# Edge-lookup stage of the GNN kernel: DVE product and reduce per whole chunk instead of per bank, with one PSUM tensor and recounted pick semaphores

A Trainium2 kernel in raw Bass, reviewed for correctness before it was run.

## The reference

~~~python
import numpy as np
import jax
import jax.numpy as jnp
def _softmax(x, axis=-1):
    return jax.nn.softmax(x, axis=axis)
def _gelu(x):
    return jax.nn.gelu(x, approximate=True)
def _silu(x):
    return jax.nn.silu(x)
def _sigmoid(x):
    return jax.nn.sigmoid(x)
def _layernorm(x, axis=-1, eps=1e-05):
    m = jnp.mean(x, axis=axis, keepdims=True)
    v = jnp.var(x, axis=axis, keepdims=True)
    return (x - m) / jnp.sqrt(v + eps)
def _scatter_add(tgt, idx, src, axis=0):
    return tgt.at[idx].add(src)
def _segment_sum(src, seg, n):
    return jax.ops.segment_sum(src, seg, n)
kernel_name = 'mk_gnn_resnorm_d4_gnn_r8_a07692'
def setup_inputs(seed: int=0):
    np.random.seed(seed)
    _w = jnp.asarray
    def _rec_inputs():
        import jax
        import jax.numpy as jnp
        _gk = jax.random.key(seed)
        x = -0.000202 + 1 * jax.random.normal(jax.random.fold_in(_gk, 1), (6250, 64), jnp.float32)
        _s = jax.random.randint(jax.random.fold_in(_gk, 2), (100000,), 0, 6250, jnp.int32)
        _d = jax.random.randint(jax.random.fold_in(_gk, 3), (100000,), 0, 6250, jnp.int32)
        _loop = jnp.arange(6250, dtype=jnp.int32)
        src = jnp.concatenate([_s, _d, _loop])
        dst = jnp.concatenate([_d, _s, _loop])
        _o = jnp.argsort(dst, stable=True)
        src = src[_o]
        dst = dst[_o]
        edge_type_8 = jax.random.randint(jax.random.fold_in(_gk, 14), (206250,), 0, 8, jnp.int32)
        edge_weight = jax.random.uniform(jax.random.fold_in(_gk, 15), (206250,), jnp.float32, 0.0, 0.999999)
        return (x, src, dst, edge_type_8, edge_weight)
    x, src, dst, edge_type_8, edge_weight = _rec_inputs()
    def _L0_gnn_setup():
        import jax, jax.numpy as jnp
        import numpy as np
        N_NODES = 12500
        N_EDGES = 125000
        HIDDEN = 64
        N_LAYERS = 4
        EPS = 1e-05
        def _rmsnorm(v, w, b):
            inv = jax.lax.rsqrt(jnp.mean(v * v, axis=-1, keepdims=True) + EPS)
            return w * (v * inv) + b
        key = jax.random.key(seed)
        ks = jax.random.split(key, 8)
        lim = 1.0 / np.sqrt(HIDDEN)
        lim_a = 1.0 / np.sqrt(2 * HIDDEN)
        return {'x': jax.random.normal(ks[0], (N_NODES, HIDDEN), jnp.float32), 'e': jax.random.randint(ks[1], (N_EDGES, 2), 0, N_NODES, jnp.int32), 'conv_W': jax.random.uniform(ks[2], (N_LAYERS, HIDDEN, HIDDEN), jnp.float32, -lim, lim), 'conv_b': jax.random.uniform(ks[3], (N_LAYERS, HIDDEN), jnp.float32, -lim, lim), 'att_W': jax.random.uniform(ks[4], (N_LAYERS, 1, 2 * HIDDEN), jnp.float32, -lim_a, lim_a), 'conv_nw': jnp.ones((N_LAYERS, HIDDEN), jnp.float32), 'conv_nb': jnp.zeros((N_LAYERS, HIDDEN), jnp.float32), 'hid_W': jax.random.uniform(ks[5], (N_LAYERS, HIDDEN, HIDDEN), jnp.float32, -lim, lim), 'hid_b': jax.random.uniform(ks[6], (N_LAYERS, HIDDEN), jnp.float32, -lim, lim), 'hid_nw': jnp.ones((N_LAYERS, HIDDEN), jnp.float32), 'hid_nb': jnp.zeros((N_LAYERS, HIDDEN), jnp.float32)}
    _L0_gnn_all = _L0_gnn_setup()
    _L0_gnn_in = {k: v for k, v in _L0_gnn_all.items() if k in ('conv_W', 'conv_b', 'att_W', 'conv_nw', 'conv_nb', 'hid_W', 'hid_b', 'hid_nw', 'hid_nb')}
    del _L0_gnn_all
    def _L1_gnn_setup():
        import jax, jax.numpy as jnp
        import numpy as np
        N_NODES = 6250
        N_EDGES = 100000
        F = 64
        N_ETYPES = 8
        key = jax.random.key(seed)
        ks = jax.random.split(key, 8)
        nfeat = jax.random.normal(ks[0], (N_NODES, F), dtype=jnp.float32)
        src = jax.random.randint(ks[1], (N_EDGES,), 0, N_NODES)
        dst = jax.random.randint(ks[2], (N_EDGES,), 0, N_NODES)
        etype = jax.random.randint(ks[3], (N_EDGES,), 0, N_ETYPES)
        scale = 1.0 / np.sqrt(F)
        head_w = jax.random.normal(ks[4], (F,), dtype=jnp.float32) * scale
        tail_w = jax.random.normal(ks[5], (F,), dtype=jnp.float32) * scale
        head_b = jnp.zeros((1,), dtype=jnp.float32)
        tail_b = jnp.zeros((1,), dtype=jnp.float32)
        rel_w = jax.random.normal(ks[6], (N_ETYPES,), dtype=jnp.float32) * scale
        return {'nfeat': nfeat, 'src': src, 'dst': dst, 'etype': etype, 'head_w': head_w, 'head_b': head_b, 'tail_w': tail_w, 'tail_b': tail_b, 'rel_w': rel_w}
    _L1_gnn_all = _L1_gnn_setup()
    _L1_gnn_in = {k: v for k, v in _L1_gnn_all.items() if k in ('head_w', 'head_b', 'tail_w', 'tail_b', 'rel_w')}
    del _L1_gnn_all
    def _L2_gnn_setup():
        import jax, jax.numpy as jnp
        import numpy as np
        N_NODES = 12500
        N_EDGES = 125000
        D = 64
        def _graph_conv(h, src, dst, n, W_root, W_rel, b):
            agg = jax.ops.segment_sum(h[src], dst, num_segments=n)
            return h @ W_root.T + agg @ W_rel.T + b
        key = jax.random.key(seed)
        ks = jax.random.split(key, 8)
        s = 1.0 / np.sqrt(D)
        x = jax.random.normal(ks[0], (N_NODES, D), dtype=jnp.float32)
        edge_index = jax.random.randint(ks[1], (2, N_EDGES), 0, N_NODES, dtype=jnp.int64)
        W1_root = jax.random.uniform(ks[2], (D, D), jnp.float32, -s, s)
        W1_rel = jax.random.uniform(ks[3], (D, D), jnp.float32, -s, s)
        b1 = jax.random.uniform(ks[4], (D,), jnp.float32, -s, s)
        W2_root = jax.random.uniform(ks[5], (D, D), jnp.float32, -s, s)
        W2_rel = jax.random.uniform(ks[6], (D, D), jnp.float32, -s, s)
        b2 = jax.random.uniform(ks[7], (D,), jnp.float32, -s, s)
        return {'x': x, 'edge_index': edge_index, 'dropout': 0, 'W1_root': W1_root, 'W1_rel': W1_rel, 'b1': b1, 'W2_root': W2_root, 'W2_rel': W2_rel, 'b2': b2}
    _L2_gnn_all = _L2_gnn_setup()
    _L2_gnn_in = {k: v for k, v in _L2_gnn_all.items() if k in ('W1_root', 'W1_rel', 'b1', 'W2_root', 'W2_rel', 'b2')}
    del _L2_gnn_all
    def _L3_gnn_setup():
        import jax, jax.numpy as jnp
        import numpy as np
        N_NODES = 6250
        N_EDGES = 200000
        N_FEAT = 64
        key = jax.random.key(seed)
        k1, k2, k3 = jax.random.split(key, 3)
        x = jax.random.normal(k1, (N_NODES, N_FEAT), dtype=jnp.float32)
        edge_index = jax.random.randint(k2, (2, N_EDGES), 0, N_NODES, dtype=jnp.int64)
        edge_weights = jax.random.uniform(k3, (N_EDGES,), dtype=jnp.float32)
        return {'x': x, 'edge_index': edge_index, 'edge_weights': edge_weights}
    _L3_gnn_all = _L3_gnn_setup()
    _L3_gnn_in = {k: v for k, v in _L3_gnn_all.items() if k in ()}
    del _L3_gnn_all
    return {'x': x, 'src': src, 'dst': dst, 'edge_type_8': edge_type_8, 'edge_weight': edge_weight, 'L0_gnn_conv_W': _L0_gnn_in['conv_W'], 'L0_gnn_conv_b': _L0_gnn_in['conv_b'], 'L0_gnn_att_W': _L0_gnn_in['att_W'], 'L0_gnn_conv_nw': _L0_gnn_in['conv_nw'], 'L0_gnn_conv_nb': _L0_gnn_in['conv_nb'], 'L0_gnn_hid_W': _L0_gnn_in['hid_W'], 'L0_gnn_hid_b': _L0_gnn_in['hid_b'], 'L0_gnn_hid_nw': _L0_gnn_in['hid_nw'], 'L0_gnn_hid_nb': _L0_gnn_in['hid_nb'], 'L1_gnn_head_w': _L1_gnn_in['head_w'], 'L1_gnn_head_b': _L1_gnn_in['head_b'], 'L1_gnn_tail_w': _L1_gnn_in['tail_w'], 'L1_gnn_tail_b': _L1_gnn_in['tail_b'], 'L1_gnn_rel_w': _L1_gnn_in['rel_w'], 'L2_gnn_W1_root': _L2_gnn_in['W1_root'], 'L2_gnn_W1_rel': _L2_gnn_in['W1_rel'], 'L2_gnn_b1': _L2_gnn_in['b1'], 'L2_gnn_W2_root': _L2_gnn_in['W2_root'], 'L2_gnn_W2_rel': _L2_gnn_in['W2_rel'], 'L2_gnn_b2': _L2_gnn_in['b2']}
def reference(x, src, dst, edge_type_8, edge_weight, L0_gnn_conv_W, L0_gnn_conv_b, L0_gnn_att_W, L0_gnn_conv_nw, L0_gnn_conv_nb, L0_gnn_hid_W, L0_gnn_hid_b, L0_gnn_hid_nw, L0_gnn_hid_nb, L1_gnn_head_w, L1_gnn_head_b, L1_gnn_tail_w, L1_gnn_tail_b, L1_gnn_rel_w, L2_gnn_W1_root, L2_gnn_W1_rel, L2_gnn_b1, L2_gnn_W2_root, L2_gnn_W2_rel, L2_gnn_b2):
    import jax
    import jax.numpy as jnp
    def _L0_gnn_ref(x, e, conv_W, conv_b, att_W, conv_nw, conv_nb, hid_W, hid_b, hid_nw, hid_nb):
        import jax, jax.numpy as jnp
        import numpy as np
        N_NODES = 12500
        N_EDGES = 125000
        HIDDEN = 64
        N_LAYERS = 4
        EPS = 1e-05
        def _rmsnorm(v, w, b):
            inv = jax.lax.rsqrt(jnp.mean(v * v, axis=-1, keepdims=True) + EPS)
            return w * (v * inv) + b
        n_nodes = x.shape[0]
        src, dst = (e[:, 0], e[:, 1])
        def scan_fn(x, p):
            W, b, Wa, nw, nb, hW, hb, hnw, hnb = p
            m = x[src] @ W.T + b
            s = x[dst] @ W.T + b
            logit = m @ Wa[:, :HIDDEN].T + s @ Wa[:, HIDDEN:].T
            a = jnp.exp(jax.nn.leaky_relu(logit, negative_slope=0.2))
            _msum = jax.ops.segment_sum(a * m, dst, num_segments=n_nodes)
            n = jax.ops.segment_sum(a, dst, num_segments=n_nodes)
            h = jax.nn.relu(x / jnp.where(n == 0.0, 1.0, n))
            x = _rmsnorm(h + x, nw, nb)
            y = jax.nn.relu(x @ hW.T + hb)
            x = _rmsnorm(x + y, hnw, hnb)
            return (x, None)
        out, _ = jax.lax.scan(scan_fn, x, (conv_W, conv_b, att_W, conv_nw, conv_nb, hid_W, hid_b, hid_nw, hid_nb))
        return out
    def _L1_gnn_ref(nfeat, src, dst, etype, head_w, head_b, tail_w, tail_b, rel_w):
        import jax, jax.numpy as jnp
        import numpy as np
        N_NODES = 6250
        N_EDGES = 100000
        F = 64
        N_ETYPES = 8
        n = nfeat.shape[0]
        el = nfeat @ head_w + head_b[0]
        er = nfeat @ tail_w + tail_b[0]
        e = el[src] + er[dst] + rel_w[etype]
        e_max = jax.ops.segment_max(e, dst, num_segments=n)
        e_exp = jnp.exp(e - e_max[dst])
        denom = jax.ops.segment_sum(e_exp, dst, num_segments=n)
        a = e_exp / denom[dst]
        out = jax.ops.segment_sum(a[:, None] * nfeat[src], dst, num_segments=n)
        return out
    def _L2_gnn_ref(x, edge_index, dropout, W1_root, W1_rel, b1, W2_root, W2_rel, b2):
        import jax, jax.numpy as jnp
        import numpy as np
        N_NODES = 12500
        N_EDGES = 125000
        D = 64
        def _graph_conv(h, src, dst, n, W_root, W_rel, b):
            agg = jax.ops.segment_sum(h[src], dst, num_segments=n)
            return h @ W_root.T + agg @ W_rel.T + b
        n = x.shape[0]
        src, dst = (edge_index[0], edge_index[1])
        h = jax.nn.relu(_graph_conv(x, src, dst, n, W1_root, W1_rel, b1))
        out = jax.nn.relu(_graph_conv(h, src, dst, n, W2_root, W2_rel, b2))
        return out
    def _L3_gnn_ref(x, edge_index, edge_weights):
        import jax, jax.numpy as jnp
        import numpy as np
        N_NODES = 6250
        N_EDGES = 200000
        N_FEAT = 64
        src = edge_index[0]
        tgt = edge_index[1]
        messages = x[src] * edge_weights[:, None]
        out = jax.ops.segment_sum(messages, tgt, num_segments=x.shape[0])
        return out
    edge_index = jnp.stack([src, dst])
    edge_index_t = jnp.stack([src, dst], axis=1)
    x = _layernorm(x + _L0_gnn_ref(x, edge_index_t, L0_gnn_conv_W, L0_gnn_conv_b, L0_gnn_att_W, L0_gnn_conv_nw, L0_gnn_conv_nb, L0_gnn_hid_W, L0_gnn_hid_b, L0_gnn_hid_nw, L0_gnn_hid_nb), axis=-1)
    x = _layernorm(x + _L1_gnn_ref(x, src, dst, edge_type_8, L1_gnn_head_w, L1_gnn_head_b, L1_gnn_tail_w, L1_gnn_tail_b, L1_gnn_rel_w), axis=-1)
    x = _layernorm(x + _L2_gnn_ref(x, edge_index, 0, L2_gnn_W1_root, L2_gnn_W1_rel, L2_gnn_b1, L2_gnn_W2_root, L2_gnn_W2_rel, L2_gnn_b2), axis=-1)
    x = _layernorm(x + _L3_gnn_ref(x, edge_index, edge_weight), axis=-1)
    return x
_drawn_inputs = setup_inputs
def setup_inputs(seed=0):
    import zlib
    import numpy as np
    out = dict(_drawn_inputs(seed))
    spreads = {'L0_gnn_conv_nw': (1.0, 0.2),
     'L0_gnn_conv_nb': (0.0, 0.1),
     'L0_gnn_hid_nw': (1.0, 0.2),
     'L0_gnn_hid_nb': (0.0, 0.1)}
    factors = {'edge_weight': 200.0,
     'L0_gnn_conv_W': 54.914,
     'L0_gnn_conv_b': 200.0,
     'L0_gnn_att_W': 31.843,
     'L1_gnn_tail_w': 200.0,
     'L1_gnn_rel_w': 188.032,
     'L2_gnn_W1_root': 2.776,
     'L2_gnn_b1': 7.602,
     'L2_gnn_b2': 64.0}
    for name, (base, spread) in spreads.items():
        noise = np.random.default_rng([zlib.crc32(name.encode()), seed]).standard_normal(out[name].shape)
        drawn = base * np.exp(spread * noise) if base else spread * noise
        out[name] = jnp.asarray(drawn.astype(out[name].dtype))
    for name, factor in factors.items():
        out[name] = (out[name] * factor).astype(out[name].dtype)
    return out
~~~

## The kernel before

This version passed the check below.

Parts that the change does not touch are left out, as marked.

~~~python
from contextlib import ExitStack
import concourse.bass as bass
from concourse import mybir
F32 = mybir.dt.float32
BF16 = mybir.dt.bfloat16
U8 = mybir.dt.uint8
FP8 = mybir.dt.float8e4
I32 = mybir.dt.int32
ALU = mybir.AluOpType
ACT = mybir.ActivationFunctionType
AX = mybir.AxisListType.X
P = 128
N = 6250
F = 64
E = 206250
NB = -(-N // P)
NP = NB * P
LAST = N - (NB - 1) * P
TT = -(-E // P)
TF = 1620
EP = P * TF
LAYERS = 4
NTYPES = 8
CH = 30
NCH = TF // CH
PB = 10
NBK = CH // PB
TC = 108
TR = 124
NR = TT // TR
GR = 4
NQ = 13
AHEAD = 4
WR = 6
RING = NQ * GR
PR = GR // 2
PRING = NQ * PR
NPAIR = TT // 2
GIT = TT // RING
WIN = 2 * P
FMAX = 3.4028234e38
ONE_FP8 = 56.0
TOP = 87.0
CAP = 1.0e38
SATURATED = 6.0e37
LEAST = 1.0e-37
TINY = 1.1754944e-38
DVE_HIGH = 43
ROOF = 3.0e19
EPS = 1e-5
ALL = [(0, NB)]
PARTS = [(0, 12), (12, 24), (24, 36), (36, NB)]
FAR = 1000000
DOWN = 2.0 ** -20
assert TT % RING == 0 and TF % CH == 0 and NR * TR == TT and TF % TC == 0 and NCH % 2 == 0
def gnn(nc, x_in, src, dst, etype, eweight, conv_W, conv_b, att_W, conv_nw, conv_nb, hid_W, hid_b, hid_nw, hid_nb,
        head_w, head_b, tail_w, tail_b, rel_w, W1_root, W1_rel, b1, W2_root, W2_rel, b2, out):
    with ExitStack() as ctx:
        def sb(name, shape, dt=F32):
            return ctx.enter_context(nc.sbuf_tensor(name, shape, dt))
        def sem(name):
            return ctx.enter_context(nc.semaphore(name))
        def dram(name, shape, dt=F32):
            return nc.dram_tensor(name, shape, dt, kind="Internal").ap()
# ... lines 65 to 68 left out
        low_rows = dram("low_rows", (TF, P), U8)
        onehots = dram("onehots", (NCH, P, CH * P), U8)
        heads_d = dram("heads_d", (EP, 1))
        scans_d = dram("scans_d", (EP, 1))
        rowptr_d = dram("rowptr_d", (NP + 16,))
        srcT_d = dram("srcT_d", (P, TT), I32)
        relT_d = dram("relT_d", (P, TT))
        wT_d = dram("wT_d", (P, TT))
        base_d = dram("base_d", (1, TT), I32)
        x_d = [dram(f"x_d{u}", (NP, F)) for u in range(4)]
        rel_d = dram("rel_d", (P, TF))
        pads = [(src_pad, src), (dst_pad, dst), (ety_pad, etype), (ew_pad, eweight)]
        arena = sb("arena", [P, 19845])
        X = sb("X", [P, NB, F])
        V = sb("V", [P, NB, F])
        xT = sb("xT", [P, NP])
        flats = sb("flats", [P, 2, TF])
        cont = sb("cont", [P, TF])
        reset = sb("reset", [P, TF])
        ohb = sb("ohb", [P, 2, CH * P], U8)
        bcast = sb("bcast", [P, 2, CH * P], U8)
        picked = sb("picked", [P, 2, PB, NB])
        ident = sb("ident", [P, P])
        iota_row = sb("iota_row", [P, WIN])
        iota_col = sb("iota_col", [P, 1])
        node_id = sb("node_id", [P, NB])
        ones_row = sb("ones_row", [1, P])
        starts = sb("starts", [P, NB], I32)
        ends = sb("ends", [P, NB], I32)
        pqs = sb("pqs", [P, NB, 2])
        table = sb("table", [P, 3, NB], BF16)
        rest = sb("rest", [P, 2, NB])
        spread = sb("spread", [P, NB])
        gath = sb("gath", [P, NB])
        small = sb("small", [P, 6, NB])
        lastc = sb("lastc", [P, 1])
        row_a = sb("row_a", [1, P])
        row_b = sb("row_b", [1, P + 1])
        rowc = sb("rowc", [1, 3, P])
        carry = sb("carry", [P, 1])
        norms = sb("norms", [P, 4, LAYERS, F])
        relw = sb("relw", [P, NTYPES])
        epsb = sb("epsb", [P, 2])
# ... lines 112 to 125 left out
        VF = V[:, :, :].rearrange("p j f -> p (j f)")
        SQ = flats[:, :, :].rearrange("p a t -> p (a t)")[:, 0:NB * F].rearrange("p (j f) -> p j f", f=F)
# ... lines 128 to 130 left out
        def view(at, n, dt=F32):
            v = arena[:, at:at + n]
            return v if dt == F32 else v.bitcast(dt)
        at = 0
        srcFi = view(0, TF, I32)
        dstFi = view(TF, TF, I32)
        lowF = view(2 * TF, TF)
        etyF = view(3 * TF, TF, I32)
        at = 4 * TF
        base_bc = view(at, TT); at += TT
        rows = [view(at + i * NR * P, NR * P) for i in range(3)]; at += 3 * NR * P
        dstT = view(at, TT); at += TT
        srcT = view(at, TT, I32); at += TT
        wT0 = view(at, TT); at += TT
        base_i = arena[0:1, 0:TT].bitcast(I32)
        assert at <= 19845
        oha = arena[:, :].bitcast(U8)[:, 0:TF * NB].rearrange("p (t a) -> p t a", a=NB)
        acc = arena[0:F, 0:NP + WIN]
        at = NP + WIN
        onewin = arena[:, at:at + WR * GR * WIN].rearrange("p (r w) -> p r w", r=WR * GR); at += WR * GR * WIN
        rowbuf = arena[:, at:at + RING * F].rearrange("p (r f) -> p r f", r=RING); at += RING * F
        g_rel = view(at, TT); at += TT
        g_w = view(at, TT); at += TT
        assert at <= 19845
        g_src = cont[:, 0:TT].bitcast(I32)
        g_base = reset[0:1, 0:TT].bitcast(I32)
        exr = VF[:, 0:NR * P]
        dstrows = xT[:, 0:NB * P].bitcast(I32)
        pb = [ctx.enter_context(nc.psum_tensor(f"bank{i}", [P, 512], F32)) for i in range(8)]
        tb = [pb[6], pb[7]]
        memz = sem("memz"); padz = sem("padz"); padded = sem("padded"); loaded = sem("loaded")
        consts = sem("consts"); identz = sem("identz")
        low_ready = sem("low_ready"); low_psum = sem("low_psum"); low_copied = sem("low_copied")
        low_stored = sem("low_stored")
        rows_ready = sem("rows_ready"); tr_psum = sem("tr_psum"); tr_copied = sem("tr_copied")
        w_psum = sem("w_psum"); w_copied = sem("w_copied")
        bb_psum = sem("bb_psum"); bb_copied = sem("bb_copied")
        tile_row = sem("tile_row"); drows = sem("drows"); rp_ready = sem("rp_ready"); rp_psum = sem("rp_psum")
        rp_copied = sem("rp_copied"); rp_stored = sem("rp_stored"); rp_loaded = sem("rp_loaded")
        en_psum = sem("en_psum"); idx_ready_n = sem("idx_ready_n")
        tile_saved = sem("tile_saved"); rel_ready = sem("rel_ready"); basei_ready = sem("basei_ready")
        bc_loaded = [sem("bc_loaded0"), sem("bc_loaded1")]
        oh_made = sem("oh_made"); oh_saved = [sem("oh_saved0"), sem("oh_saved1")]
        x_ready = sem("x_ready"); xt_psum = sem("xt_psum"); xt_copied = sem("xt_copied")
        pq_psum = sem("pq_psum"); table_ready = sem("table_ready"); spread_ready = sem("spread_ready")
        heads_done = sem("heads_done"); heads_loaded = sem("heads_loaded"); heads_zero = sem("heads_zero")
        oh_loaded = [sem("oh_loaded0"), sem("oh_loaded1")]
        pick_psum = sem("pick_psum"); pick_read = sem("pick_read"); pick_mul = sem("pick_mul")
        last_ready = sem("last_ready"); row_psum = sem("row_psum"); crow_ready = sem("crow_ready")
        col_psum = sem("col_psum")
# ... lines 181 to 193 left out
        NXG = -(-NB // 4)
        NMG = -(-NB // 8)
        ENDS_PER = 16 * NB
        NLOAD = 29
# ... lines 198 to 202 left out
        def _(sp):
# ... lines 204 to 240 left out
            for tile, pad in zip(rows, (dst_pad, src_pad, ew_pad)):
                v = pad[0:TT * P].rearrange("(c r e) -> r c e", r=TR, e=P)
                dstv = tile[0:TR, :].rearrange("r (c e) -> r c e", e=P)
                sp.dma_start(dstv if pad is ew_pad else dstv.bitcast(I32), v).then_inc(tile_row, 16)
            for c in range(TF // TC):
                sp.wait_ge(low_copied, c + 1)
# ... lines 247 to 251 left out
            with sp.Fori(1, NCH // 2) as i:
                for h in range(2):
                    sp.wait_ge(oh_made, i * 2 + (h - 1))
                    sp.sem_inc(sp_ok, 1)
                    sp.dma_start(onehots[bass.ds(i * 2 + (h - 2), 1)].rearrange("a p e -> (a p) e"), ohb[:, h, :]).then_inc(oh_saved[h], 16)
                    sp.dma_start(bcast[:, h, :], lows[bass.ds(i * 2 + h, 1), :].rearrange("a e -> (a e)").partition_broadcast(P)).then_inc(bc_loaded[h], 16)
            for h in range(2):
                sp.wait_ge(oh_made, NCH - 1 + h)
                sp.dma_start(onehots[NCH - 2 + h], ohb[:, h, :]).then_inc(oh_saved[h], 16)
            sp.wait_ge(rp_copied, 1)
            sp.dma_start(rowptr_d[0:NP].rearrange("(j p) -> j p", p=P), picked[0:NB, 0, :, :].rearrange("j a b -> j (a b)")[:, 0:P]).then_inc(rp_stored, 16)
            sp.dma_start(rowptr_d[NP:NP + 1].unsqueeze(0), ones_row[0:1, 0:1]).then_inc(rp_stored, 16)
            sp.wait_ge(rp_stored, 32)
            sp.dma_start(picked[0:NB, 1, :, :].rearrange("j a b -> j (a b)")[:, 0:P], rowptr_d[1:NP + 1].rearrange("(j p) -> j p", p=P)).then_inc(rp_loaded, 16)
            sp.wait_ge(rel_ready, 1)
            sp.wait_ge(tr_copied, 8)
            sp.wait_ge(w_copied, 4)
            sp.dma_start(relT_d, dstT).then_inc(tile_saved, 16)
            sp.dma_start(srcT_d, srcT).then_inc(tile_saved, 16)
            sp.dma_start(wT_d, wT0).then_inc(tile_saved, 16)
            sp.dma_start(base_d, base_i).then_inc(tile_saved, 16)
            sp.wait_ge(rel_w_ready, 1)
            sp.dma_start(rel_d, reset[:, :]).then_inc(tile_saved, 16)
            sp.wait_ge(heads_zero, 1)
            sp.dma_start(heads_d.rearrange("(p t) a -> p (t a)", t=TF), zF).then_inc(heads_loaded, 16)
            def pick_loads(k):
                for h in range(2):
                    if k == 0:
                        sp.wait_ge(oh_saved[h], 16 * (NCH // 2))
                    else:
                        sp.wait_ge(pick_psum, k * NCH * NBK - (1 - h) * NBK)
                    sp.dma_start(ohb[:, h, :], onehots[h]).then_inc(oh_loaded[h], 16)
                with sp.Fori(1, NCH // 2) as i:
                    for h in range(2):
                        sp.wait_ge(pick_psum, i * (2 * NBK) + (k * NCH * NBK - (1 - h) * NBK))
                        sp.sem_inc(sp_ok, 1)
                        sp.dma_start(ohb[:, h, :], onehots[bass.ds(i * 2 + h, 1)].rearrange("a p e -> (a p) e")).then_inc(oh_loaded[h], 16)
            def heads_in(n):
                sp.wait_ge(heads_done, ENDS_PER * (n + 1))
                sp.dma_start(zF, heads_d.rearrange("(p t) a -> p (t a)", t=TF)).then_inc(heads_loaded, 16)
            def scan_out(n, tile):
                sp.wait_ge(scan_ready, n + 1)
                sp.dma_start(scans_d.rearrange("(p t) a -> p (t a)", t=TF), tile).then_inc(scan_stored, 16)
            for k in range(LAYERS):
                pick_loads(k)
                heads_in(k)
                scan_out(k, zF)
            whole, tail = node_dram(x_in)
            sp.wait_ge(x_ready, 2 * LAYERS + 1)
            sp.dma_start(V[:, 0:NB - 1, :], whole).then_inc(x_back, 16)
            sp.dma_start(V[0:LAST, NB - 1, :], tail).then_inc(x_back, 16)
            sp.wait_ge(x_ready, 2 * LAYERS + 2)
            sp.dma_start(relF, rel_d).then_inc(x_back, 16)
            pick_loads(LAYERS)
            heads_in(LAYERS)
            scan_out(LAYERS, zF)
            heads_in(LAYERS + 1)
            scan_out(LAYERS + 1, peF)
            sp.wait_ge(scan_stored, 16 * (LAYERS + 2))
            sp.wait_ge(arena_free, 1)
# ... lines 312 to 331 left out
        def _(pool):
            nc.gpsimd.iota(iota_row[:, :], pattern=[[1, WIN]], base=0, channel_multiplier=0,
                           allow_small_or_imprecise_dtypes=True).then_inc(consts, 1)
            nc.gpsimd.iota(iota_col[:, :], pattern=[[0, 1]], base=0, channel_multiplier=1,
                           allow_small_or_imprecise_dtypes=True).then_inc(consts, 1)
            nc.gpsimd.iota(node_id[:, :], pattern=[[P, NB]], base=0, channel_multiplier=1,
                           allow_small_or_imprecise_dtypes=True).then_inc(consts, 1)
            pool.wait_ge(rp_ready, 1)
            for j in range(NB):
                nc.gpsimd.indirect_dma_start(out=dstrows[:, j * P:(j + 1) * P], out_offset=None,
                                             in_=dst_pad.rearrange("(t e) -> t e", e=P),
                                             in_offset=bass.IndirectOffsetOnAxis(ap=starts[:, j:j + 1], axis=0)).then_inc(drows, 16)
            pool.wait_ge(mask_free, 1)
            for a in range(DVE_HIGH, NB):
                nc.gpsimd.tensor_scalar(oha[:, :, a], peF, float(a), None, ALU.is_equal).then_inc(pool_masked, 1)
            def scatter_heads(n):
                pool.wait_ge(spread_ready, n + 1)
                pool.wait_ge(heads_loaded, 16 * (n + 1))
                for j in range(NB):
                    nc.gpsimd.indirect_dma_start(out=heads_d, out_offset=bass.IndirectOffsetOnAxis(ap=starts[:, j:j + 1], axis=0),
                                                 in_=spread[:, j:j + 1], in_offset=None).then_inc(heads_done, 16)
            def gather_ends(n, stored):
                pool.wait_ge(scan_stored, 16 * stored)
                for g, (lo, hi) in enumerate(PARTS):
                    for j in range(lo, hi):
                        nc.gpsimd.indirect_dma_start(out=gath[:, j:j + 1], out_offset=None, in_=scans_d,
                                                     in_offset=bass.IndirectOffsetOnAxis(ap=ends[:, j:j + 1], axis=0)).then_inc(ends_gathered[g], 16)
            for k in range(LAYERS):
                scatter_heads(k)
# ... lines 361 to 365 left out
            for u in range(4):
                pool.wait_ge(x_stored, 16 * (u + 1))
                with pool.Fori(0, GIT) as i:
                    for h in range(NQ):
# ... lines 370 to 372 left out
                        for j in range(GR):
                            nc.gpsimd.indirect_dma_start(out=rowbuf[:, h * GR + j, :], out_offset=None, in_=x_d[u],
                                                         in_offset=bass.IndirectOffsetOnAxis(ap=stage[:, h, j:j + 1], axis=0)).then_inc(landed[h], 16)
        @block.scalar
        def _(act):
# ... lines 378 to 381 left out
            for a, (tile, done) in enumerate([(dstT, tr_copied), (srcT, tr_copied), (wT0, w_copied)]):
                for g in range(4):
                    n = min(4, NR - 4 * g) * TR
                    act.wait_ge(tr_psum if a < 2 else w_psum, 4 * a + g + 1 if a < 2 else g + 2)
                    nc.scalar.copy(tile[:, 4 * g * TR:4 * g * TR + n], tb[g % 2][:, 0:n]).then_inc(done, 1)
            for g in range(4):
                act.wait_ge(bb_psum, g + 1)
                nc.scalar.copy(base_bc[:, g * (TT // 4):(g + 1) * (TT // 4)], pb[g][:, 0:TT // 4]).then_inc(bb_copied, 1)
            act.wait_ge(half_ready, 1)
            act.wait_ge(bb_copied, 4)
# ... lines 392 to 410 left out
            for k in range(LAYERS):
                copy_xt(2 * k)
                act.wait_ge(logit_ready, k + 1)
                nc.scalar.activation(peF, peF, ACT.Exp).then_inc(exp_ready, 1)
                root(PARTS)
                copy_xt(2 * k + 1)
# ... lines 417 to 419 left out
            act.wait_ge(logit_ready, LAYERS + 1)
            nc.scalar.activation(peF, peF, ACT.Exp).then_inc(exp_ready, 1)
            act.wait_ge(arena_free, 1)
            for g in range(4):
# ... lines 424 to 447 left out
        def _(pe):
# ... lines 449 to 456 left out
            for l in range(2):
                mm = nc.tensor.transpose(pb[4][0:F, 128 + l * F:128 + (l + 1) * F], relsw[:, l, :], ident[0:F, 0:F])
            mm.then_inc(w_psum, 1)
            pe.wait_ge(low_ready, 1)
            for c in range(TF // TC):
# ... lines 462 to 467 left out
            for a in range(3):
                for g in range(4):
# ... lines 470 to 474 left out
                    for c in range(4 * g, min(4 * g + 4, NR)):
                        mm = nc.tensor.transpose(tb[g % 2][:, (c - 4 * g) * TR:(c - 4 * g + 1) * TR],
                                                 rows[a][0:TR, c * P:(c + 1) * P], ident[0:TR, 0:TR])
                    mm.then_inc(tr_psum if a < 2 else w_psum, 1)
                if a == 0:
                    pe.wait_ge(tr_copied, 4)
                    for g in range(4):
                        nc.tensor.matmul(pb[g][:, 0:TT // 4], ones_row[0:1, :], dstT[0:1, g * (TT // 4):(g + 1) * (TT // 4)],
                                         start=True, stop=True).then_inc(bb_psum, 1)
            pe.wait_ge(w_copied, 4)
            pe.wait_ge(rp_ready, 2)
            nc.tensor.transpose(tb[0][0:NB, 0:P], small[:, 2, :], ident[:, :]).then_inc(rp_psum, 1)
            pe.wait_ge(rp_loaded, 16)
            nc.tensor.transpose(tb[1][:, 0:NB], picked[0:NB, 1, :, :].rearrange("j a b -> j (a b)")[:, 0:P],
                                ident[0:NB, 0:NB]).then_inc(en_psum, 1)
            pe.wait_ge(last_ready, 1)
            nc.tensor.transpose(tb[0][0:1, 0:P], lastc[:, :], ident[:, :]).then_inc(row_psum, 1)
            pe.wait_ge(idx_ready_n, 1)
            def transpose_x(e):
                pe.wait_ge(x_ready, e + 1 if e < 2 * LAYERS else e + 2)
                for g in range(NXG):
                    if e or g >= 2:
                        pe.wait_ge(xt_copied, e * NXG + g - 1)
                    for j in range(4 * g, min(4 * g + 4, NB)):
                        mm = nc.tensor.transpose(tb[g % 2][0:F, (j - 4 * g) * P:(j - 4 * g + 1) * P], X[:, j, :], ident[:, :])
                    mm.then_inc(xt_psum, 1)
                pe.wait_ge(xt_copied, (e + 1) * NXG)
            def scalars(k):
                for j in range(NB):
                    mm = nc.tensor.matmul(pb[0][:, 2 * j:2 * j + 2], xT[0:F + 1, j * P:(j + 1) * P], uv[:, k, :],
                                          start=True, stop=True)
                mm.then_inc(pq_psum, 1)
            def pick(k):
                pe.wait_ge(table_ready, k + 1)
                def chunk(h, first, banks_free):
                    for b in range(NBK):
                        if banks_free is not None:
                            pe.wait_ge(pick_read, banks_free + b)
                            pe.sem_inc(pe_ok, 1)
                        for t in range(PB):
                            c = (b * PB + t) * P
                            for s in range(3):
                                mm = nc.tensor.matmul(pb[h * NBK + b][:, t * NB:(t + 1) * NB], ohb[:, h, c:c + P].bitcast(FP8),
                                                      table[:, s, :], start=(s == 0), stop=(s == 2))
                        mm.then_inc(pick_psum, 1)
                for h in range(2):
                    pe.wait_ge(oh_loaded[h], 16 * (k * (NCH // 2) + 1))
                    chunk(h, True, None if k == 0 else (k * NCH - 2 + h) * NBK + 1)
                with pe.Fori(1, NCH // 2) as i:
                    for h in range(2):
                        pe.wait_ge(oh_loaded[h], i * 16 + 16 * (k * (NCH // 2) + 1))
                        pe.sem_inc(pe_ok, 1)
                        chunk(h, False, i * (2 * NBK) + ((k * NCH - 2 + h) * NBK + 1))
            def carries(n):
                pe.wait_ge(last_ready, n + 2)
                nc.tensor.transpose(tb[0][0:1, 0:P], lastc[:, :], ident[:, :]).then_inc(row_psum, 1)
                pe.wait_ge(crow_ready, n + 1)
                nc.tensor.transpose(tb[1][:, 0:1], row_b[0:1, 0:P], ident[0:1, 0:1]).then_inc(col_psum, 1)
            def products(n, weights, more=None):
                for g in range(NMG):
                    if g >= 6:
                        pe.wait_ge(mm_read, n * NMG + g - 5)
                    for j in range(8 * g, min(8 * g + 8, NB)):
                        o = pb[g % 6][:, (j - 8 * g) * F:(j - 8 * g + 1) * F]
                        mm = nc.tensor.matmul(o, xT[0:F + 1, j * P:(j + 1) * P], weights, start=True, stop=more is None)
                        if more is not None:
                            mm = nc.tensor.matmul(o, acc[:, j * P:(j + 1) * P], more, start=False, stop=True)
                    mm.then_inc(mm_psum, 1)
            for k in range(LAYERS):
                transpose_x(2 * k)
                scalars(k)
                pick(k)
                carries(2 * k)
                carries(2 * k + 1)
# ... lines 549 to 553 left out
            for n in range(4):
                if n == 3:
                    pe.wait_ge(ex_rows, 16)
                    for g in range(4):
                        if g >= 2:
                            pe.wait_ge(w_copied, 4 + g - 1)
                        for c in range(4 * g, min(4 * g + 4, NR)):
                            mm = nc.tensor.transpose(tb[g % 2][:, (c - 4 * g) * TR:(c - 4 * g + 1) * TR],
                                                     exr[0:TR, c * P:(c + 1) * P], ident[0:TR, 0:TR])
                        mm.then_inc(gw_ready, 1)
                    pe.wait_ge(w_copied, 8)
                carries(2 * LAYERS + n)
            def sums(u):
                def part(h, turns, parts):
                    pe.wait_ge(landed[h], turns)
                    pe.wait_ge(win_ready, parts)
                    for j in range(PR):
                        for s in range(2):
                            w = (h % WR) * GR + 2 * j + s
                            mm = nc.tensor.matmul(pb[(h * PR + j) % 8][0:F, 0:WIN], rowbuf[:, h * GR + 2 * j + s, :], onewin[:, w, :],
                                                  start=(s == 0), stop=(s == 1))
                        mm.then_inc(sum_psum, 1)
                with pe.Fori(0, GIT) as i:
                    for h in range(NQ):
                        part(h, i * (16 * GR) + 16 * GR * (u * GIT + 1), i * NQ + (u * GIT * NQ + h + 1))
            def acc_rows(n):
                pe.wait_ge(added, (4 if n else 1) * NPAIR)
                for g in range(NMG):
                    if g >= 6:
                        pe.wait_ge(at_read, n * NMG + g - 5)
                    for j in range(8 * g, min(8 * g + 8, NB)):
                        mm = nc.tensor.transpose(pb[g % 6][:, (j - 8 * g) * F:(j - 8 * g + 1) * F], acc[:, j * P:(j + 1) * P],
                                                 ident[0:F, 0:F])
                    mm.then_inc(at_psum, 1)
            for u in range(4):
                if u in (1, 2):
# ... lines 590 to 599 left out
        def _(dve):
# ... lines 601 to 611 left out
            dve.wait_ge(consts, 3)
            nc.vector.tensor_scalar(ident[:, :], iota_row[:, 0:P], iota_col[:, 0:1], None, ALU.is_equal).then_inc(identz, 2)
            dve.wait_ge(loaded, 16 * NLOAD)
            link(nc.vector.tensor_scalar(junk.bitcast(I32), srcFi, 127, None, ALU.bitwise_and))
# ... lines 616 to 629 left out
            for a in range(2):
                nc.vector.tensor_copy(rows[a][0:TR, :], rows[a][0:TR, :].bitcast(I32)).then_inc(rows_ready, 1)
            nc.vector.tensor_scalar(gath[:, :], node_id[:, :], 0.5, None, ALU.subtract).then_inc(half_ready, 1)
            def columns(h):
                nc.vector.tensor_scalar(ohb[:, h, :], bcast[:, h, :], iota_col[:, 0:1], ONE_FP8, ALU.is_equal,
                                        ALU.mult).then_inc(oh_made, 1)
            for h in range(2):
                dve.wait_ge(bc_loaded[h], 16)
# ... lines 638 to 662 left out
            dve.wait_ge(rp_psum, 1)
            nc.vector.tensor_copy(picked[0:NB, 0, :, :].rearrange("j a b -> j (a b)")[:, 0:P], tb[0][0:NB, 0:P]).then_inc(rp_copied, 1)
            dve.wait_ge(en_psum, 1)
            link(nc.vector.tensor_scalar(small[:, 4, :], tb[1][:, 0:NB], -1.0, None, ALU.add))
# ... lines 667 to 680 left out
            nc.vector.memset(lastc[:, :], 0.0).then_inc(idx_ready_n, 1)
            dve.wait_ge(oh_made, NCH)
            link(nc.vector.memset(xT[F:F + 1, :], 1.0))
            dve.wait_ge(tile_saved, 80)
            dve.wait_ge(w_copied, 4)
            nc.vector.memset(row_a[:, :], 0.0).then_inc(mask_free, 1)
            for a in range(DVE_HIGH):
                nc.vector.tensor_scalar(oha[:, :, a], peF, float(a), None, ALU.is_equal).then_inc(masked, 1)
            dve.wait_ge(masked, DVE_HIGH)
            dve.wait_ge(pool_masked, NB - DVE_HIGH)
# ... lines 691 to 695 left out
            def scale_rows(lo, hi):
# ... lines 697 to 700 left out
                link(nc.vector.tensor_reduce(total, SQ[:, lo:hi, :], AX, ALU.add))
                nc.vector.tensor_scalar(fits, total, FMAX * DOWN, None, ALU.is_le).then_inc(var_ready, 1)
                dve.wait_ge(std_ready, norm_parts[0])
                link(nc.vector.reciprocal(inv, root))
# ... lines 705 to 708 left out
                link(nc.vector.tensor_tensor(inv, inv, total, ALU.mult))
                link(nc.vector.scalar_tensor_tensor(inv, inv, DOWN ** 0.5, fits, ALU.mult, ALU.mult))
            def rmsnorm(l, which, lo, hi):
                scale_rows(lo, hi)
                w = norms[:, which, l, :].unsqueeze(1).to_broadcast([P, hi - lo, F])
                b = norms[:, which + 1, l, :].unsqueeze(1).to_broadcast([P, hi - lo, F])
                v = V[:, lo:hi, :]
                link(nc.vector.tensor_tensor(v, v, bc(small[:, 3, :], lo, hi), ALU.mult))
                link(nc.vector.tensor_tensor(v, v, w, ALU.mult))
                ins = nc.vector.tensor_tensor(X[:, lo:hi, :], v, b, ALU.add)
                if hi == NB:
                    ins.then_inc(x_ready, 1)
                else:
                    link(ins)
            def layernorm():
                link(nc.vector.tensor_reduce(small[:, 4, :], V[:, :, :], AX, ALU.add))
                link(nc.vector.tensor_scalar(small[:, 4, :], small[:, 4, :], 1.0 / F, None, ALU.mult))
                link(nc.vector.tensor_tensor(V[:, :, :], V[:, :, :], bc(small[:, 4, :], 0, NB), ALU.subtract))
                scale_rows(0, NB)
                nc.vector.tensor_tensor(X[:, :, :], V[:, :, :], bc(small[:, 3, :], 0, NB), ALU.mult).then_inc(x_ready, 1)
            def pick(k):
                dve.wait_ge(pq_psum, k + 1)
                link(nc.vector.tensor_copy(pqs[:, :, :], pb[0][:, 0:2 * NB].rearrange("p (j c) -> p j c", c=2)))
                nc.vector.tensor_copy(spread[:, :], pqs[:, :, 1]).then_inc(spread_ready, 1)
                link(nc.vector.tensor_copy(table[:, 0, :], pqs[:, :, 0]))
                link(nc.vector.tensor_tensor(rest[:, 0, :], pqs[:, :, 0], table[:, 0, :], ALU.subtract))
                link(nc.vector.tensor_copy(table[:, 1, :], rest[:, 0, :]))
                link(nc.vector.tensor_tensor(rest[:, 1, :], rest[:, 0, :], table[:, 1, :], ALU.subtract))
                nc.vector.tensor_copy(table[:, 2, :], rest[:, 1, :]).then_inc(table_ready, 1)
                base = k * NCH * NBK
                with dve.Fori(0, NCH // 2) as i:
                    for b in range(2 * NBK):
                        t = i * (2 * CH) + b * PB
                        dve.wait_ge(pick_psum, i * (2 * NBK) + (base + b + 1))
                        nc.vector.tensor_tensor(picked[:, b % 2, :, :], pb[b][:, 0:PB * NB].rearrange("p (t a) -> p t a", a=NB),
                                                oha[:, bass.ds(t, PB), :], ALU.mult).then_inc(pick_read, 1)
                        dve.wait_ge(pick_read, i * (2 * NBK) + (base + b + 1))
                        dve.sem_inc(dve_ok, 1)
                        nc.vector.tensor_reduce(peF[:, bass.ds(t, PB)], picked[:, b % 2, :, :], AX, ALU.add).then_inc(pick_sum, 1)
                dve.wait_ge(pick_sum, base + NCH * NBK)
            def scan(n, tile, data, factors, row, op0, op1, first):
                link(nc.vector.tensor_tensor_scan(junk, factors, data, first, op0, op1))
                nc.vector.tensor_copy(lastc[:, :], junk[:, TF - 1:TF]).then_inc(last_ready, 1)
                dve.wait_ge(row_psum, n + 2)
                link(nc.vector.tensor_copy(row_a[:, :], tb[0][0:1, 0:P]))
                link(nc.vector.memset(row_b[:, 0:1], first))
                nc.vector.tensor_tensor_scan(row_b[:, 1:P + 1], row, row_a[:, :], first, op0, op1).then_inc(crow_ready, 1)
                dve.wait_ge(col_psum, n + 1)
                link(nc.vector.tensor_copy(carry[:, :], tb[1][:, 0:1]))
                return nc.vector.tensor_tensor_scan(tile, factors, data, carry[:, 0:1], op0, op1)
            def spread_heads(n, event):
                dve.wait_ge(heads_loaded, 16 * (event + 2))
                link(scan(n, zF, zF, cont[:, :], rowc[:, 0, :], ALU.mult, ALU.add, 0.0))
            def all_ends(times):
                for g, (lo, hi) in enumerate(PARTS):
                    dve.wait_ge(ends_gathered[g], 16 * (hi - lo) * times)
            for k in range(LAYERS):
                pick(k)
                spread_heads(2 * k, k)
                link(nc.vector.tensor_tensor(peF, peF, zF, ALU.add))
                link(nc.vector.scalar_tensor_tensor(peF, peF, 0.2, peF, ALU.mult, ALU.max))
                nc.vector.tensor_scalar(peF, peF, TOP, None, ALU.min).then_inc(logit_ready, 1)
                dve.wait_ge(exp_ready, k + 1)
                link(nc.vector.scalar_tensor_tensor(peF, peF, TINY, peF, ALU.is_ge, ALU.mult))
                scan(2 * k + 1, zF, peF, reset[:, :], rowc[:, 1, :], ALU.min, ALU.add, 0.0).then_inc(scan_ready, 1)
                for g, (lo, hi) in enumerate(PARTS):
                    dve.wait_ge(ends_gathered[g], 16 * (hi - lo) * (k + 1))
# ... lines 776 to 801 left out
            link(nc.vector.tensor_scalar(reset[:, :], cont[:, :], 1.0, CAP, ALU.subtract, ALU.mult))
            scan(2 * LAYERS + 1, zF, peF, reset[:, :], rowc[:, 2, :], ALU.add, ALU.max, -CAP).then_inc(scan_ready, 1)
            all_ends(LAYERS + 1)
            nc.vector.tensor_copy(spread[:, :], gath[:, :]).then_inc(spread_ready, 1)
            spread_heads(2 * LAYERS + 2, LAYERS + 1)
            link(nc.vector.tensor_tensor(peF, peF, zF, ALU.subtract))
            nc.vector.tensor_scalar(peF, peF, 0.0, None, ALU.min).then_inc(logit_ready, 1)
            dve.wait_ge(exp_ready, LAYERS + 1)
            nc.vector.memset(row_a[:, :], 0.0).then_inc(scan_ready, 1)
            link(nc.vector.tensor_scalar(reset[:, :], cont[:, :], CAP, None, ALU.mult))
            dve.wait_ge(gw_ready, 4)
            scan(2 * LAYERS + 3, zF, peF, reset[:, :], rowc[:, 1, :], ALU.min, ALU.add, 0.0).then_inc(scan_ready, 1)
            all_ends(LAYERS + 2)
            link(nc.vector.reciprocal(small[:, 5, :], gath[:, :]))
            def sums(u, weighted):
# ... lines 817 to 824 left out
                def add_part(h, t0, count):
                    for j in range(PR):
                        first = nc.vector.value_load(g_base[0:1, bass.ds(t0 + 2 * j, 1)], min_val=0, max_val=N - 1)
                        dve.wait_ge(sum_psum, count + (j + 1))
                        win = acc[:, bass.ds(first, WIN)]
                        nc.vector.tensor_tensor(win, pb[(h * PR + j) % 8][0:F, 0:WIN], win, ALU.add).then_inc(added, 1)
                        dve.wait_ge(added, count + (j + 1))
                with dve.Fori(0, GIT) as i:
# ... lines 833 to 841 left out
            def from_acc(n, scale):
                for g in range(NMG):
# ... lines 844 to 846 left out
                    if scale:
                        nc.vector.tensor_tensor(V[:, lo:hi, :], p, small[:, 5, lo:hi].unsqueeze(2).to_broadcast([P, hi - lo, F]),
                                                ALU.mult).then_inc(at_read, 1)
                    else:
                        nc.vector.tensor_tensor(V[:, lo:hi, :], p, X[:, lo:hi, :], ALU.add).then_inc(at_read, 1)
                dve.wait_ge(at_read, (n + 1) * NMG)
                if scale:
# ... lines 854 to 856 left out
            for u in (1, 2):
# ... lines 858 to 860 left out
                for g in range(NMG):
# ... lines 862 to 864 left out
                    if u == 1:
                        nc.vector.tensor_scalar(X[:, lo:hi, :], p, 0.0, None, ALU.max).then_inc(mm_read, 1)
                    else:
                        nc.vector.scalar_tensor_tensor(V[:, lo:hi, :], p, 0.0, V[:, lo:hi, :], ALU.max, ALU.add).then_inc(mm_read, 1)
                dve.wait_ge(mm_read, (LAYERS + u) * NMG)
                if u == 1:
# ... lines 871 to 876 left out
_INS = ['x', 'src', 'dst', 'edge_type_8', 'edge_weight', 'L0_gnn_conv_W', 'L0_gnn_conv_b', 'L0_gnn_att_W', 'L0_gnn_conv_nw',
# ... lines 878 to 880 left out
def kernel(**inputs):
# ... lines 882 to 887 left out
    for name in _INS:
        a = _np.ascontiguousarray(inputs[name])
        arrays[f"in_{name}_dram"] = a
        args.append(nc.dram_tensor(f"in_{name}_dram", a.shape, _mybir.dt.from_np(a.dtype), kind="ExternalInput").ap())
    args.append(nc.dram_tensor("out_dram", (N, F), _mybir.dt.float32, kind="ExternalOutput").ap())
# ... lines 893 to 896 left out
~~~

## The change

The per-edge table lookup multiplies one-hot chunks by a three-part bf16 table into PSUM, masks the result by tile and sums it. Each 30-column chunk fills three PSUM banks, and until now each bank had its own VectorE multiply, reduce and semaphore step. The change declares PSUM as one `[P, 8, 512]` tensor, so that a single `tensor_tensor` and a single `tensor_reduce` handle all three banks of a chunk. `picked` grows to a whole chunk per half, and `pick_psum`, `pick_read` and `pick_sum` now count chunks.

~~~diff
--- before.py
+++ after.py
@@ -86,9 +86,9 @@
         cont = sb("cont", [P, TF])
         reset = sb("reset", [P, TF])
         ohb = sb("ohb", [P, 2, CH * P], U8)
         bcast = sb("bcast", [P, 2, CH * P], U8)
-        picked = sb("picked", [P, 2, PB, NB])
+        picked = sb("picked", [P, 2, CH, NB])
         ident = sb("ident", [P, P])
         iota_row = sb("iota_row", [P, WIN])
         iota_col = sb("iota_col", [P, 1])
         node_id = sb("node_id", [P, NB])
@@ -155,9 +155,10 @@
         g_src = cont[:, 0:TT].bitcast(I32)
         g_base = reset[0:1, 0:TT].bitcast(I32)
         exr = VF[:, 0:NR * P]
         dstrows = xT[:, 0:NB * P].bitcast(I32)
-        pb = [ctx.enter_context(nc.psum_tensor(f"bank{i}", [P, 512], F32)) for i in range(8)]
+        psum = ctx.enter_context(nc.psum_tensor("psum", [P, 8, 512], F32))
+        pb = [psum[:, i, :] for i in range(8)]
         tb = [pb[6], pb[7]]
         memz = sem("memz"); padz = sem("padz"); padded = sem("padded"); loaded = sem("loaded")
         consts = sem("consts"); identz = sem("identz")
         low_ready = sem("low_ready"); low_psum = sem("low_psum"); low_copied = sem("low_copied")
@@ -278,13 +279,13 @@
                 for h in range(2):
                     if k == 0:
                         sp.wait_ge(oh_saved[h], 16 * (NCH // 2))
                     else:
-                        sp.wait_ge(pick_psum, k * NCH * NBK - (1 - h) * NBK)
+                        sp.wait_ge(pick_psum, k * NCH - (1 - h))
                     sp.dma_start(ohb[:, h, :], onehots[h]).then_inc(oh_loaded[h], 16)
                 with sp.Fori(1, NCH // 2) as i:
                     for h in range(2):
-                        sp.wait_ge(pick_psum, i * (2 * NBK) + (k * NCH * NBK - (1 - h) * NBK))
+                        sp.wait_ge(pick_psum, i * 2 + (k * NCH - (1 - h)))
                         sp.sem_inc(sp_ok, 1)
                         sp.dma_start(ohb[:, h, :], onehots[bass.ds(i * 2 + h, 1)].rearrange("a p e -> (a p) e")).then_inc(oh_loaded[h], 16)
             def heads_in(n):
                 sp.wait_ge(heads_done, ENDS_PER * (n + 1))
@@ -505,27 +506,27 @@
                                           start=True, stop=True)
                 mm.then_inc(pq_psum, 1)
             def pick(k):
                 pe.wait_ge(table_ready, k + 1)
-                def chunk(h, first, banks_free):
+                def chunk(h):
                     for b in range(NBK):
-                        if banks_free is not None:
-                            pe.wait_ge(pick_read, banks_free + b)
-                            pe.sem_inc(pe_ok, 1)
                         for t in range(PB):
                             c = (b * PB + t) * P
-                            for s in range(3):
+                            for r in range(3):
                                 mm = nc.tensor.matmul(pb[h * NBK + b][:, t * NB:(t + 1) * NB], ohb[:, h, c:c + P].bitcast(FP8),
-                                                      table[:, s, :], start=(s == 0), stop=(s == 2))
-                        mm.then_inc(pick_psum, 1)
+                                                      table[:, r, :], start=(r == 0), stop=(r == 2))
+                    mm.then_inc(pick_psum, 1)
                 for h in range(2):
                     pe.wait_ge(oh_loaded[h], 16 * (k * (NCH // 2) + 1))
-                    chunk(h, True, None if k == 0 else (k * NCH - 2 + h) * NBK + 1)
+                    if k:
+                        pe.wait_ge(pick_read, k * NCH - 1 + h)
+                    chunk(h)
                 with pe.Fori(1, NCH // 2) as i:
                     for h in range(2):
                         pe.wait_ge(oh_loaded[h], i * 16 + 16 * (k * (NCH // 2) + 1))
+                        pe.wait_ge(pick_read, i * 2 + (k * NCH - 1 + h))
                         pe.sem_inc(pe_ok, 1)
-                        chunk(h, False, i * (2 * NBK) + ((k * NCH - 2 + h) * NBK + 1))
+                        chunk(h)
             def carries(n):
                 pe.wait_ge(last_ready, n + 2)
                 nc.tensor.transpose(tb[0][0:1, 0:P], lastc[:, :], ident[:, :]).then_inc(row_psum, 1)
                 pe.wait_ge(crow_ready, n + 1)
@@ -734,19 +735,21 @@
                 link(nc.vector.tensor_tensor(rest[:, 0, :], pqs[:, :, 0], table[:, 0, :], ALU.subtract))
                 link(nc.vector.tensor_copy(table[:, 1, :], rest[:, 0, :]))
                 link(nc.vector.tensor_tensor(rest[:, 1, :], rest[:, 0, :], table[:, 1, :], ALU.subtract))
                 nc.vector.tensor_copy(table[:, 2, :], rest[:, 1, :]).then_inc(table_ready, 1)
-                base = k * NCH * NBK
+                base = k * NCH
                 with dve.Fori(0, NCH // 2) as i:
-                    for b in range(2 * NBK):
-                        t = i * (2 * CH) + b * PB
-                        dve.wait_ge(pick_psum, i * (2 * NBK) + (base + b + 1))
-                        nc.vector.tensor_tensor(picked[:, b % 2, :, :], pb[b][:, 0:PB * NB].rearrange("p (t a) -> p t a", a=NB),
-                                                oha[:, bass.ds(t, PB), :], ALU.mult).then_inc(pick_read, 1)
-                        dve.wait_ge(pick_read, i * (2 * NBK) + (base + b + 1))
+                    for h in range(2):
+                        t = i * (2 * CH) + h * CH
+                        dve.wait_ge(pick_psum, i * 2 + (base + h + 1))
+                        banks = psum[:, h * NBK:(h + 1) * NBK, 0:PB * NB].rearrange("p b (t a) -> p b t a", a=NB)
+                        nc.vector.tensor_tensor(picked[:, h, :, :].rearrange("p (b t) a -> p b t a", t=PB), banks,
+                                                oha[:, bass.ds(t, CH), :].rearrange("p (b t) a -> p b t a", t=PB),
+                                                ALU.mult).then_inc(pick_read, 1)
+                        dve.wait_ge(pick_read, i * 2 + (base + h + 1))
                         dve.sem_inc(dve_ok, 1)
-                        nc.vector.tensor_reduce(peF[:, bass.ds(t, PB)], picked[:, b % 2, :, :], AX, ALU.add).then_inc(pick_sum, 1)
-                dve.wait_ge(pick_sum, base + NCH * NBK)
+                        nc.vector.tensor_reduce(peF[:, bass.ds(t, CH)], picked[:, h, :, :], AX, ALU.add).then_inc(pick_sum, 1)
+                dve.wait_ge(pick_sum, base + NCH)
             def scan(n, tile, data, factors, row, op0, op1, first):
                 link(nc.vector.tensor_tensor_scan(junk, factors, data, first, op0, op1))
                 nc.vector.tensor_copy(lastc[:, :], junk[:, TF - 1:TF]).then_inc(last_ready, 1)
                 dve.wait_ge(row_psum, n + 2)
~~~

## The check

The check is the build for the chip, then a run in the instruction-level simulator with its race detector on. The run must end, and the outputs must be finite and agree with the reference within bounds. The ways it can end:

A. it passes
B. a data race: two accesses to the same memory (SBUF, PSUM or DRAM) that nothing orders, a PSUM bank conflict among them
C. a semaphore race: a wait that different increments can meet, or an increment or clear that is not ordered with a wait and can change what the wait sees
D. deadlock or hang: instructions wait on each other for ever, whether the build finds the cycle, the simulator stops, or the run times out
E. NaN or inf turns up in an output or on the way
F. wrong values: finite, but they differ from the reference by more than the check allows
G. a read of memory that was never written or still holds another tile's data, or an access out of bounds
H. the build refuses the kernel: no space, an operand or instruction that the hardware rules do not allow, or a check of the builder such as low-precision accumulation
I. the chip stops the program with an error

## The review, before the run

**Semaphore counts.** NCH is 54, so every layer gives 27 trips of two halves. `pick_psum`, `pick_read` and `pick_sum` each gain 54 per layer.

- PE: chunk 2i+h of layer k overwrites the banks of chunk 2i+h-2. It needs `pick_read` ≥ 54k + 2i + h - 1, and the loop waits for `i * 2 + (k * NCH - 1 + h)`. The peeled trip waits for `k * NCH - 1 + h`, the same formula with i = 0. Layer 0 needs no wait there.
- SP: reloading `ohb[:, h]` needs chunk 2i+h-2 finished, which is `pick_psum` ≥ 54k + 2i + h - 1. The code waits for `i * 2 + (k * NCH - (1 - h))`, which is equal. The peeled waits are 54k-1 and 54k, both correct.
- DVE: chunk 2i+h needs `pick_psum` ≥ 54k + 2i + h + 1, and that is what is written. The exit wait `base + NCH` equals all reduces so far.
- Each of these semaphores has one incrementing engine. Constants such as -1 at k = 0 are safe because i starts at 1, and the old code had -5 in the same place.

**Deadlock.** PE chunk c needs the product of c-2 and the load of c. The load of c needs PE chunk c-2. DVE c needs PE c. No cycle exists.

**PSUM ordering.** Half 0 owns banks 0–2 and half 1 owns banks 3–5, so the wide DVE read never touches the banks PE is filling. `mm.then_inc(pick_psum, 1)` now sits on the last of 90 matmuls. The Trainium skill's TensorE page says matmuls complete in program order, so one increment covers all three banks. `pb[0]` also carries the `scalars` output; DVE copies it to `pqs` before `table_ready`, which PE awaits. After the loop, `carries` waits on `last_ready`, which follows the `pick_sum` wait, so banks are free before `products`.

**`picked`.** A product writes half h, the wait on `pick_read` orders the reduce behind it, and the next writer of that half comes two chunks later. That is the old alternation with longer rows. The early row-pointer use takes `[:, 0:P]` of a row that grew from 490 to 1470 elements. Its DMA and transpose are finished through `rp_loaded` and `en_psum`.

**Shapes.** `banks` is [128, 3, 10, 49] with steps 512, 49 and 1. `oha` and `picked` split 30 into 3×10 in the same order. Column t = 60i + 30h matches the one-hot chunk. All 490 columns read in each bank are written, so no unwritten gap is read.

**Operand rules.** Each operand has three free dimensions, and the skill's DVE scalar-operand page describes a layout of three 3-D patterns. Only one input is in PSUM. The advanced-details page allows one instruction to read several PSUM banks.

**PSUM as one tensor.** It is exactly 16 KiB per partition. Each `pb[i]` starts on a bank boundary, and every matmul output stays inside one bank. The `pb` entries become access patterns instead of handles. Slicing and partition slicing of access patterns already occur in `rows` and `acc`.

**SBUF space.** `picked` grows from 3920 to 11760 bytes per partition. The visible tensors then sum to about 194.6 kB against about 213 kB usable. The omitted declarations have about 18 kB left. The omitted names seen in use, such as `uv`, `relsw` and `stage`, look small.

**Two waits before one `sem_inc`.** The PE loop now has two register waits in a row. `sums` already does this with `landed` and `win_ready`.

**Numerics.** The accumulation is the same three bf16 parts, followed by the same 49-term reduce.

**Least trusted.** The build deserves the least trust: the SBUF total with its hidden lines, and acceptance of the three-bank, three-dimensional operand with a dynamic `oha` slice. A left-out line that still waits on the old per-bank counts would also hurt, but nothing visible suggests one.

A 88%, B 3%, C 1%, D 2%, E 0.5%, F 1%, G 1%, H 3%, I 0.5%.

Forecast: A.

## The result

The version passed the check.

## Why

The change regroups the work of one lookup and recounts three semaphores. It holds because every printed wait on them was rewritten to the new unit and each wide access stays inside one half of the buffers.

**Counts.** `NCH` is 1620 / 30 = 54, so each call of `pick` adds 54 to `pick_psum`, `pick_read` and `pick_sum`. Number the chunks c = 54k + 2i + h.
- PE overwrites the banks of chunk c-2, so it needs `pick_read` at c-1. The line `pe.wait_ge(pick_read, i * 2 + (k * NCH - 1 + h))` gives exactly that, and the peeled pair gives the same with i = 0.
- SP refills `ohb[:, h, :]` after PE has read chunk c-2. The line `sp.wait_ge(pick_psum, i * 2 + (k * NCH - (1 - h)))` is also c-1.
- DVE waits for c+1 on `pick_psum`, then for c+1 on `pick_read` before the reduce.

A constant one lower in the PE wait would have let matmuls write banks that DVE was still reading. Old units left in SP alone would have stopped the program in the first layer. At i = 1, h = 0 the old wait asks for 3, while PE has signalled only its two peeled chunks. PE's next chunk then needs the load that stands behind that SP wait.

**PSUM.** Half 0 owns banks 0 to 2 and half 1 owns banks 3 to 5; `tb` keeps 6 and 7. `mm.then_inc(pick_psum, 1)` moved outside the loop over b, so it sits on the last of 90 matmuls, and matmuls complete in program order. Had it stayed inside the loop with the new waits, DVE's wait for the first chunk would have been met when only one of its three banks was full.

Each accumulation of three matmuls starts and stops before the next one begins in that bank. No accumulation is left open for a later start to disturb.

**`pb[0]`.** `scalars` writes it, DVE copies it to `pqs`, and `table_ready` comes from a later DVE instruction. PE waits for `table_ready` before its first chunk.

**`picked`.** The product of chunk c reuses the half that the reduce of c-2 read. Between them DVE waits for the product of c-1, which follows that reduce in DVE's in-order queue. The wait before the reduce of c covers the write-then-read side.

**Shapes and space.** The bank view takes 490 of 512 columns in three banks, and PE writes all 490. Splitting 30 as 3 by 10 orders `picked`, `oha` and the banks alike. The printed SBUF tensors sum to about 194.6 kB per partition.

**Not settled.** The left-out lines were not read: they hold the rest of the SBUF declarations, the `pick(LAYERS)` calls of PE and DVE, and any other use of these semaphores. The pass shows only that they fit. None of the three slips above was run, and no timing is shown.

## On a chip

The pass leaves open how one VectorE read across three PSUM banks behaves on the chip next to TensorE writes in the other three, and whether the wider instructions are any faster. The code keeps the two engines on different banks, but no chip run is shown (not run).

## The review in hindsight

The forecast was right. The deciding step was recounting each wait in chunks: "It needs `pick_read` ≥ 54k + 2i + h - 1, and the loop waits for `i * 2 + (k * NCH - 1 + h)`." It did the same for SP and DVE and for the peeled trips, and then checked that the wide read stays in the half PE is not filling. That closed the race and the hang.

One step was thinner than the rest. For the reuse of `picked` it said "the next writer of that half comes two chunks later" and called it "the old alternation". Distance alone orders nothing. What orders the reuse is `dve.wait_ge(pick_read, i * 2 + (base + h + 1))` for the chunk in between, together with DVE's in-order queue. The conclusion stands, but the line was not named.

The review also left the accumulation groups inside one bank unstated. They are unchanged and safe.

Its least trusted place, the build with its SBUF total and the three-bank operand, was a fair choice, because the printed code could not close it fully. The pass closed it.

## What to carry to other kernels

When a change makes one signal stand for more work, check that the instructions it covers complete in program order, as matmuls do and separate DMAs do not, before moving the increment to the last of them, and rewrite every wait on that semaphore in the new unit, in peeled trips as well as loops. Number the work items and compare each wait with the item whose buffer is being reused. When an operand grows to span several PSUM banks, check that no bank it covers is being read or written by another engine at that time. For a buffer reused on one engine, name the wait that orders the reuse instead of relying on distance in the program.
